# A change to a kernel

A Trainium2 kernel in Tile for eight cores. Each change is traced through the code before it is run; then its result is given, and at the end why.

## The inputs

From the reference program:

~~~python
kernel_name = 'mk_decoder_preln_d1_seqx_r8_e9571b'
~~~

The reference program's inputs, by name, type and shape, before any split over the cores:

~~~text
x: bfloat16 [16, 64, 128]
ctx_768: bfloat16 [16, 64, 96]
L0_attn_Wq: bfloat16 [128, 128]
L0_attn_bq: bfloat16 [128]
L0_attn_Wk: bfloat16 [128, 128]
L0_attn_bk: bfloat16 [128]
L0_attn_Wv: bfloat16 [128, 128]
L0_attn_bv: bfloat16 [128]
L0_attn_Wo: bfloat16 [128, 128]
L0_attn_bo: bfloat16 [128]
L0_xattn_Wq: bfloat16 [128, 512]
L0_xattn_Wk: bfloat16 [96, 512]
L0_xattn_Wv: bfloat16 [96, 512]
L0_xattn_Wo: bfloat16 [512, 128]
L0_xattn_bo: bfloat16 [128]
L0_ffn_gate_w: bfloat16 [128, 8]
L0_ffn_exp_gate: bfloat16 [8, 128, 176]
L0_ffn_exp_up: bfloat16 [8, 128, 176]
L0_ffn_exp_down: bfloat16 [8, 176, 128]
L0_ffn_sh_gate: bfloat16 [2, 128, 176]
L0_ffn_sh_up: bfloat16 [2, 128, 176]
L0_ffn_sh_down: bfloat16 [2, 176, 128]
~~~

## The kernel

This version passes the check below.

~~~python
import numpy as np
import ml_dtypes
from concourse import mybir
import concourse.bass as bass
AF = mybir.ActivationFunctionType
ALU = mybir.AluOpType
AX = mybir.AxisListType
BF = mybir.dt.bfloat16
F32 = mybir.dt.float32
F16 = mybir.dt.float16
I32 = mybir.dt.int32
ALLC = ("core_a", "core_b", "hbm")
def input_shard_spec():
    return {"x": (ALLC, None, None), "ctx_768": (ALLC, None, None)}
def _consts():
    p = np.arange(128)
    ident = np.eye(128, dtype=np.float32)
    dim = p % 8
    inv = 1.0 / 10000.0 ** (2.0 * (dim // 2) / 8.0)
    pos = (p % 64)[None, :]
    ang = inv[:, None] * pos
    cos = np.cos(ang)
    sin = np.sin(ang) * np.where(dim % 2 == 0, -1.0, 1.0)[:, None]
    mask = np.zeros((128, 4, 128), np.float32)
    for j in range(4):
        mask[(p // 8) % 4 == j, j, :] = 1.0
    ones32 = np.zeros((128, 2, 32), np.float32)
    for hp in range(2):
        for i2 in range(2):
            c0 = 16 * i2 + 8 * hp
            ones32[64 * hp:64 * hp + 64, i2, c0:c0 + 8] = 1.0
    bones = np.zeros((128, 128), np.float32)
    bones[:64, :64] = 1.0
    bones[64:, 64:] = 1.0
    ones2 = np.zeros((128, 2), np.float32)
    ones2[:64, 0] = 1.0
    ones2[64:, 1] = 1.0
    bf = ml_dtypes.bfloat16
    cstb = np.concatenate([bones, ones32.reshape(128, 64), mask.reshape(128, 512), ones2], axis=1).astype(bf)
    trig = np.concatenate([cos, sin], axis=1).astype(np.float32)
    return cstb, trig, ident
def kernel(tc, ins, outs):
    nc = tc.nc
    out = outs[0]
    V, S, G, T, Y = nc.vector, nc.scalar, nc.gpsimd, nc.tensor, nc.sync
    cstb_np, trig_np, idf_np = _consts()
    cstb_d = nc.inline_tensor(cstb_np, name="kcstb")
    idf_d = nc.inline_tensor(idf_np, name="kidf")
    trig_d = nc.inline_tensor(trig_np, name="ktrig")
    def after(later, earlier):
        tc.add_manual_dep(later.ins, earlier.ins.name,
                          mybir.DependencyInfo(mybir.DependencyClass.NoSync, mybir.DependencyReason.DATA),
                          reason="order")
    with tc.sbuf_pool(name="sb", bufs=1) as sb, tc.psum_pool(name="ps", bufs=1) as ps:
        def st(shape, dt=BF, name=None, tag=None):
            return sb.tile(list(shape), dt, name=name, tag=tag or name)
        def bank(k, shape, name, n=1):
            return ps.tile(list(shape), F32, name=name, offset=2048 * k)
        x = st([128, 128], BF, "x")
        cstb = st([128, 706], BF, "cstb")
        idf = st([128, 128], F32, "idf")
        trig = st([128, 2, 128], F32, "trig")
        wqk = st([128, 2, 128], BF, "wqk")
        wvo = st([128, 2, 128], BF, "wvo")
        bcol = st([128, 5], BF, "bcol")
        ctx = st([128, 96], BF, "ctx")
        xwq = st([128, 512], BF, "xwq")
        xwk = st([96, 512], BF, "xwk")
        xwv = st([96, 512], BF, "xwv")
        xwo = st([128, 4, 128], BF, "xwo")
        gw = st([128, 8], BF, "gw")
        wg = st([128, 8, 176], BF, "wg")
        wgB = st([128, 8, 64], BF, "wgB")
        wuB = st([128, 8, 64], BF, "wuB")
        wu = st([128, 8, 176], BF, "wu")
        sg = st([128, 2, 176], BF, "sg")
        su = st([128, 2, 176], BF, "su")
        wdA = st([128, 8, 128], BF, "wdA")
        wdB = st([128, 8, 128], BF, "wdB")
        sdn = st([128, 3, 128], BF, "sdn")
        def col(k, src):
            return dict(out=bcol[:, k:k + 1], in_=ins[src][:].unsqueeze(1), allow_slow_non_contiguous=True)
        S.preload_act_table_set("natural_log_exp_and_others")
        Y.dma_start(out=x[:], in_=ins["x"][:].flatten_outer_dims())
        S.dma_start(out=wqk[:, 0, :], in_=ins["L0_attn_Wq"][:])
        Y.dma_start(out=wqk[:, 1, :], in_=ins["L0_attn_Wk"][:])
        S.dma_start(**col(0, "L0_attn_bq"))
        Y.dma_start(**col(1, "L0_attn_bk"))
        Y.dma_start(out=trig[:].rearrange("p a f -> p (a f)"), in_=trig_d[:])
        Y.dma_start(out=cstb[:], in_=cstb_d[:])
        Y.dma_start(out=wvo[:, 0, :], in_=ins["L0_attn_Wv"][:])
        Y.dma_start(out=wvo[:, 1, :], in_=ins["L0_attn_Wo"][:])
        Y.dma_start(out=ctx[:], in_=ins["ctx_768"][:].flatten_outer_dims())
        Y.dma_start(out=xwk[:], in_=ins["L0_xattn_Wk"][:])
        Y.dma_start(out=xwv[:], in_=ins["L0_xattn_Wv"][:])
        Y.dma_start(out=xwq[:], in_=ins["L0_xattn_Wq"][:])
        Y.dma_start(out=xwo[:], in_=ins["L0_xattn_Wo"][:].rearrange("(c p) e -> p c e", p=128))
        Y.dma_start(out=gw[:], in_=ins["L0_ffn_gate_w"][:])
        V32 = st([128, 2, 8, 32], F16, "V32")
        Kbd = st([128, 4, 2, 2, 64], F16, "Kbd")
        Vbd = st([128, 2, 4, 2, 64], F16, "Vbd")
        onef = st([128, 128], F32, "onef")
        isw_t = st([128, 2, 128], BF, "isw")
        cen = st([128, 128], BF, "cen")
        half = st([128, 128], BF, "half")
        avg = st([128, 128], BF, "avg")
        epst = st([128, 1], F32, "epst")
        shift = st([128, 1], F32, "shift")
        m8b = st([128, 8], F32, "m8b")
        ident = isw_t[:, 0, :]
        swap = isw_t[:, 1, :]
        isw = isw_t[:].rearrange("p a f -> p (a f)")
        G.memset(onef[:], 1.0)
        id_i = G.affine_select(out=ident, in_=onef[:], pattern=[[-1, 128]], base=0, channel_multiplier=1,
                        compare_op=ALU.is_equal, fill=0.0)
        wz = st([128, 512], BF, "wz")
        V.memset(avg[:], 1.0 / 128.0)
        V.memset(wz[:], 0.0)
        V.memset(epst[:], 1e-5)
        V.memset(shift[:], -20.0)
        V.memset(Kbd[:], 0.0)
        id2 = ident.rearrange("p (a b) -> p a b", b=2)
        sw2 = swap.rearrange("p (a b) -> p a b", b=2)
        V.tensor_copy(sw2[:, :, 0], id2[:, :, 1])
        sw_i = V.tensor_copy(sw2[:, :, 1], id2[:, :, 0])
        for k, src in ((2, "L0_attn_bv"), (3, "L0_attn_bo"), (4, "L0_xattn_bo")):
            after(G.dma_start(**col(k, src)), id_i)
        after(G.memset(V32[:], 0.0), id_i)
        G.tensor_scalar_add(cen[:], ident, -1.0 / 128.0)
        after(G.memset(Vbd[:], 0.0), id_i)
        G.tensor_scalar_mul(half[:], ident, 0.5)
        for t, v in ((m8b[:], 3.0e38), (wgB[:, :, 48:64], 0.0), (wuB[:, :, 48:64], 0.0), (wdB[:], 0.0)):
            after(G.memset(t, v), id_i)
        Y.dma_start(out=wg[:], in_=ins["L0_ffn_exp_gate"][:].rearrange("e d f -> d e f"))
        Y.dma_start(out=wu[:], in_=ins["L0_ffn_exp_up"][:].rearrange("e d f -> d e f"))
        Y.dma_start(out=sg[:], in_=ins["L0_ffn_sh_gate"][:].rearrange("e d f -> d e f"))
        Y.dma_start(out=su[:], in_=ins["L0_ffn_sh_up"][:].rearrange("e d f -> d e f"))
        ed = ins["L0_ffn_exp_down"]
        Y.dma_start(out=wdA[:], in_=ed[:, 0:128, :].rearrange("e f d -> f e d"))
        Y.dma_start(out=wdB[0:48, 0::2, :], in_=ed[0::2, 128:176, :].rearrange("e f d -> f e d"))
        Y.dma_start(out=wdB[64:112, 1::2, :], in_=ed[1::2, 128:176, :].rearrange("e f d -> f e d"))
        sdf = ins["L0_ffn_sh_down"][:].rearrange("e f d -> (e f) d")
        Y.dma_start(out=sdn[:, 0:2, :], in_=sdf[0:256, :].rearrange("(c f) d -> f c d", f=128))
        Y.dma_start(out=sdn[0:96, 2, :], in_=sdf[256:352, :])
        Y.dma_start(out=idf[:], in_=idf_d[:])
        G.tensor_copy(wgB[:, :, 0:48], wg[:, :, 128:176])
        G.tensor_copy(wuB[:, :, 0:48], wu[:, :, 128:176])
        bones = cstb[:, 0:128]
        ones32 = cstb[:, 128:192].rearrange("p (i c) -> p i c", i=2)
        mask = cstb[:, 192:704].rearrange("p (j s) -> p j s", j=4)
        ones2 = cstb[:, 704:706]
        def bbc(k, n):
            return bcol[:, k:k + 1].to_broadcast([128, n])
        def warm(n, cols, bk, prev):
            d = bank(bk, [128, 512], f"warm{bk}")
            for _ in range(n):
                m = T.matmul(d[:, 0:cols], lhsT=avg[:], rhs=wz[:, 0:cols], start=True, stop=True)
                if prev is not None:
                    after(m, prev)
                prev = m
            return prev
        s6 = st([128, 6], F32, "s6")
        mv = st([128, 2], F32, "mv")
        ln1 = st([128, 1], F32, "ln1")
        r1 = st([128, 1], F32, "r1")
        xn = st([128, 128], F16, "xn")
        xnT = st([128, 128], F16, "xnT")
        after(V.bn_stats(s6[:], x[:]), sw_i)
        V.bn_aggr(mv[:], s6[:])
        S.activation(ln1[:], mv[:, 1:2], AF.Ln, bias=epst[:])
        S.activation(r1[:], ln1[:], AF.Exp, scale=-0.5)
        V.tensor_scalar(xn[:], x[:], mv[:, 0:1], r1[:], ALU.subtract, ALU.mult)
        pw = bank(0, [128, 4, 128], "pw")
        w_i = warm(5, 448, 6, None)
        after(T.matmul(pw[:, 0:2, :], lhsT=wqk[:, 0, :], rhs=isw, start=True, stop=True), w_i)
        pw_i = T.matmul(pw[:, 2:4, :], lhsT=wqk[:, 1, :], rhs=isw, start=True, stop=True)
        wT = st([128, 4, 128], BF, "wT")
        S.copy(wT[:], pw[:])
        pt = bank(2, [128, 128], "pt")
        pt_i = T.matmul(pt[:], lhsT=xn[:], rhs=ident, start=True, stop=True)
        after(pt_i, warm(1, 448, 6, pw_i))
        S.copy(xnT[:], pt[:])
        pqk = bank(3, [128, 4, 128], "pqk")
        bqk = bcol[:, 0:2].unsqueeze(2).to_broadcast([128, 2, 128])
        after(T.matmul(pqk[:, 0::2, :], lhsT=ident, rhs=bqk, start=True, stop=False, skip_group_check=True), pt_i)
        T.matmul(pqk[:, 1::2, :], lhsT=swap, rhs=bqk, start=False, stop=False, skip_group_check=True)
        for k in range(4):
            qk_i = T.matmul(pqk[:, k, :], lhsT=wT[:, k, :], rhs=xnT[:], start=False, stop=True, skip_group_check=True)
        qk4 = pqk[:].rearrange("p (a b) f -> p b a f", b=2)
        t1 = st([128, 2, 128], F16, "t1")
        t2 = st([128, 2, 128], F16, "t2")
        qkr = st([128, 2, 128], F16, "qkr")
        V.tensor_mul(t1[:], qk4[:, 0], trig[:, 0:1, :].to_broadcast([128, 2, 128]))
        V.tensor_mul(t2[:], qk4[:, 1], trig[:, 1:2, :].to_broadcast([128, 2, 128]))
        V.tensor_add(qkr[:], t1[:], t2[:])
        qe = st([128, 4, 128], F16, "qe")
        qe_i = V.tensor_mul(qe[:], qkr[:, 0:1, :].to_broadcast([128, 4, 128]), mask)
        pvo = bank(1, [128, 4, 128], "pvo")
        w_i = warm(1, 128, 6, qk_i)
        after(T.matmul(pvo[:, 0, :], lhsT=wvo[:, 0, :], rhs=ident, start=True, stop=True), w_i)
        T.matmul(pvo[:, 1, :], lhsT=wvo[:, 1, :], rhs=ident, start=True, stop=True)
        T.matmul(pvo[:, 2, :], lhsT=wvo[:, 1, :], rhs=cen[:], start=True, stop=True)
        T.matmul(pvo[:, 3, :], lhsT=x[:], rhs=ident, start=True, stop=True)
        wvoT = st([128, 2, 128], BF, "wvoT")
        woc = st([128, 128], F16, "woc")
        xT = st([128, 128], BF, "xT")
        S.copy(wvoT[:], pvo[:, 0:2, :])
        S.copy(woc[:], pvo[:, 2, :])
        S.copy(xT[:], pvo[:, 3, :])
        pv = bank(2, [128, 2, 128], "pv")
        for hp in range(2):
            for b in range(2):
                T.matmul(pv[64 * hp:64 * hp + 64, b, :], lhsT=bbc(2, 64), rhs=ident,
                         start=(b == 0), stop=False, skip_group_check=True)
        for b in range(2):
            for hp in range(2):
                T.matmul(pv[64 * hp:64 * hp + 64, b, :], lhsT=xnT[:, 64 * b:64 * b + 64], rhs=wvoT[:, 0, :],
                         start=False, stop=True, skip_group_check=True)
        pv5 = pv[:].rearrange("p b (g i h d) -> p b g i h d", g=4, i=2, h=2)
        for hp in range(2):
            for i2 in range(2):
                c0 = 16 * i2 + 8 * hp
                S.copy(V32[64 * hp:64 * hp + 64, :, i2::2, c0:c0 + 8],
                       pv5[64 * hp:64 * hp + 64, :, :, i2, hp, :])
        pctx = bank(0, [96, 128], "pctx")
        T.matmul(pctx[:], lhsT=ctx[:], rhs=ident, start=True, stop=True)
        ctxT = st([96, 128], BF, "ctxT")
        S.copy(ctxT[:], pctx[:])
        kv_i = []
        pk = bank(0, [128, 4, 2, 64], "pk")
        for c in range(4):
            kv_i.append(T.matmul(pk[:, c], lhsT=xwk[:, 128 * c:128 * c + 128], rhs=ctxT[:], start=True, stop=True))
        for hp in range(2):
            after(V.tensor_copy(Kbd[64 * hp:64 * hp + 64, :, :, hp, :], pk[64 * hp:64 * hp + 64]), qe_i)
        pxv = bank(3, [128, 2, 4, 64], "pxv")
        xwv4 = xwv[:].rearrange("p (c h d) -> p c h d", c=4, h=2)
        for b in range(2):
            for hp in range(2):
                kv_i.append(T.matmul(pxv[64 * hp:64 * hp + 64, b], lhsT=ctxT[:, 64 * b:64 * b + 64],
                                     rhs=xwv4[:, :, hp, :], start=True, stop=True))
        xws = st([128, 4], F32, "xws")
        xwoc = st([128, 4, 128], F16, "xwoc")
        yout = st([128, 128], BF, "yout")
        onec = st([128, 1], BF, "onec")
        G.memset(onec[:], 1.0)
        flag = st([1, 1], I32, "flag")
        def submax(sc, k, X):
            sbt = st([128, 128], F32, "smx" + X)
            V.tensor_copy(sbt[:], sc)
            ptr = bank(k, [128, 128], "ptr")
            T.transpose(ptr[:], sbt[:], idf[:])
            mx = st([128, 2], F32, "mx" + X)
            V.reduce_max(mx[:], ptr[:].rearrange("p (h t) -> p h t", h=2), AX.X)
            nm = st([128, 2, 64], BF, "nm" + X)
            V.tensor_scalar_mul(nm[:], mx[:].unsqueeze(2).to_broadcast([128, 2, 64]), -1.0)
            T.matmul(sc, lhsT=nm[:].rearrange("p h t -> p (h t)"), rhs=ident, start=False, stop=True,
                     skip_group_check=True)
        def tail(safe):
            X = "s" if safe else ""
            if safe:
                S.preload_act_table_set("natural_log_exp_and_others")
            P = st([128, 4, 2, 2, 64], BF, "P" + X)
            for gg in range(2):
                sc = bank(4 + 2 * gg, [128, 2, 512], f"sc{gg}")
                for g2 in range(2):
                    g = 2 * gg + g2
                    o4 = sc[:, g2, 0:256].rearrange("p (i b s) -> p i b s", i=2, b=2)
                    for hp in range(2):
                        for b in range(2):
                            sc_i = T.matmul(o4[64 * hp:64 * hp + 64, :, b, :],
                                     lhsT=qkr[32 * g:32 * g + 32, 1, 64 * b:64 * b + 64],
                                     rhs=qe[32 * g:32 * g + 32, hp::2, 64 * b:64 * b + 64],
                                     start=(b == 0), stop=True, skip_group_check=True)
                    if safe:
                        for k in range(2):
                            submax(sc[:, g2, 128 * k:128 * k + 128], 2, X)
                S.activation(P[:, 2 * gg:2 * gg + 2].rearrange("p g i b s -> p g (i b s)"),
                             sc[:, :, 0:256], AF.Exp, scale=8.0 ** -0.5,
                             bias=0.0 if safe else shift[:])
            if not safe:
                for k_i in kv_i:
                    after(k_i, sc_i)
            oz = bank(4, [128, 128], "oz")
            oo = bank(2, [128, 128], "oo")
            for gg in range(2):
                for g in (2 * gg, 2 * gg + 1):
                    for i2 in range(2):
                        oz_i = T.matmul(oz[32 * g:32 * g + 32, :], lhsT=ones32[:, i2, :], rhs=P[:, g, i2],
                                 start=(i2 == 0), stop=(i2 == 1), skip_group_check=True, tile_position=(0, 32 * g))
                for g in (2 * gg, 2 * gg + 1):
                    for b in range(2):
                        for i2 in range(2):
                            after(T.matmul(oo[32 * g:32 * g + 32, 64 * b:64 * b + 64], lhsT=V32[:, b, 2 * g + i2, :],
                                           rhs=P[:, g, i2, b, :], start=(b == 0 and i2 == 0), stop=(i2 == 1),
                                           skip_group_check=True, tile_position=(0, 32 * g)), oz_i)
            lz = st([128, 128], F32, "lz" + X)
            rz = st([128, 128], F32, "rz" + X)
            S.activation(lz[:], oz[:], AF.Ln)
            S.activation(rz[:], lz[:], AF.Exp, scale=-1.0)
            oT = st([128, 128], F16, "oT" + X)
            oT_i = V.tensor_mul(oT[:], oo[:], rz[:])
            pc = bank(1, [128, 128], "pc")
            def add_pc(first, w, r, stop=False):
                return T.matmul(pc[:], lhsT=w, rhs=r, start=first, stop=stop, skip_group_check=True)
            nT_i = [None]
            norm_i = [None]
            def norm(sfx, bk, wb, prev):
                sq = st([128, 128], BF, "sq" + sfx)
                S.activation(sq[:], pc[:], AF.Square)
                pvar = bank(bk, [128, 128], "pvar" + sfx)
                v_i = T.matmul(pvar[:], lhsT=avg[:], rhs=sq[:], start=True, stop=True)
                if not safe:
                    after(v_i, warm(1, 448, wb, prev))
                    norm_i[0] = warm(3, 448, wb, v_i)
                ln = st([128, 128], F32, "ln" + sfx)
                r = st([128, 128], F32, "r" + sfx)
                S.activation(ln[:], pvar[:], AF.Ln, bias=epst[:])
                e = S.activation(r[:], ln[:], AF.Exp, scale=-0.5)
                nT = st([128, 128], F16, "nT" + sfx)
                nT_i[0] = V.tensor_mul(nT[:], pc[:], r[:])
                return nT, e
            add_pc(True, cen[:], xT[:])
            add_pc(False, cen[:], bbc(3, 128))
            pc_i = add_pc(False, woc[:], oT[:], True)
            if not safe:
                for hp in range(2):
                    vb_i = V.tensor_copy(Vbd[64 * hp:64 * hp + 64, :, :, hp, :], pxv[64 * hp:64 * hp + 64])
                    after(vb_i, oT_i)
                zs = bank(0, [128, 24], "zs")
                for b in range(2):
                    for i in range(8):
                        zs_i = T.matmul(zs[64 * b:64 * b + 64, 2 * i:2 * i + 2], lhsT=P[:, i // 2, i % 2, b, :],
                                        rhs=ones2, start=(i == 0), stop=True, skip_group_check=True)
                after(pc_i, warm(1, 384, 7, zs_i))
            xq_i = [None, None]
            n2T, _ = norm("2" + X, 6, 7, pc_i)
            xq = [st([128, 2, 128], F16, f"xq{k}" + X) for k in range(2)]
            for k in range(2):
                pq = bank(3 if k == 0 else 7, [128, 2, 128], f"pq{k}")
                for c2 in range(2):
                    c = 2 * k + c2
                    pq_i = T.matmul(pq[:, c2, :], lhsT=xwq[:, 128 * c:128 * c + 128], rhs=n2T[:], start=True, stop=True)
                    if not safe and c == 0:
                        after(pq_i, norm_i[0])
                if k == 0:
                    xq_i[k] = S.copy(xq[k][:], pq[:])
                else:
                    xq_i[k] = V.tensor_copy(xq[k][:], pq[:])
            w_i = None if safe else warm(1, 224, 2, pq_i)
            xs = [bank(4 + k, [128, 256], f"xs{k}") for k in range(2)]
            xz = [bank(6 + k, [128, 256], f"xz{k}") for k in range(2)]
            xPs = [st([128, 2, 2, 64], BF, f"xP{k}" + X) for k in range(2)]
            for cc in range(2):
                for c2 in range(2):
                    for b in range(2):
                        xs_i = T.matmul(xs[cc][:, 128 * c2 + 64 * b:128 * c2 + 64 * b + 64],
                                        lhsT=Kbd[:, 2 * cc + c2, b].rearrange("p h t -> p (h t)"),
                                        rhs=xq[cc][:, c2, 64 * b:64 * b + 64], start=(c2 == 0 and b == 0), stop=True,
                                        skip_group_check=True)
                        if not safe:
                            after(xs_i, w_i)
                if safe:
                    for k in range(2):
                        submax(xs[cc][:, 128 * k:128 * k + 128], 2, X)
                S.activation(xPs[cc][:].rearrange("p c b s -> p (c b s)"), xs[cc][:], AF.Exp, scale=0.125)
            xoT = [st([128, 2, 128], F16, f"xoT{k}" + X) for k in range(2)]
            w_i = None if safe else warm(1, 288, 2, xs_i)
            for cc in range(2):
                xz_i = T.matmul(xz[cc][:], lhsT=bones, rhs=xPs[cc][:], start=True, stop=True)
                if not safe:
                    after(xz_i, w_i)
            xlz = [st([128, 256], F32, f"xlz{k}" + X) for k in range(2)]
            xrz = [st([128, 256], F32, f"xrz{k}" + X) for k in range(2)]
            for cc in range(2):
                S.activation(xlz[cc][:], xz[cc][:], AF.Ln)
            for cc in range(2):
                xP = xPs[cc]
                xo = bank(2 if cc == 0 else 3, [128, 2, 2, 64], f"xo{cc}")
                for c2 in range(2):
                    for b in range(2):
                        xo_i = T.matmul(xo[:, c2, b, :], lhsT=Vbd[:, b, 2 * cc + c2].rearrange("p h d -> p (h d)"),
                                        rhs=xP[:, c2, b, :], start=True, stop=True)
                        after(xo_i, xz_i)
                S.activation(xrz[cc][:], xlz[cc][:], AF.Exp, scale=-1.0)
                xm_i = V.tensor_mul(xoT[cc][:].rearrange("p c s -> p (c s)"), xo[:].rearrange("p c b s -> p (c b s)"),
                                    xrz[cc][:])
            if not safe:
                for c in range(4):
                    for b in range(2):
                        k = 16 + 2 * c
                        after(T.matmul(zs[64 * b:64 * b + 64, k:k + 2], lhsT=xPs[c // 2][:, c % 2, b, :], rhs=ones2,
                                       start=False, stop=True, skip_group_check=True), xo_i)
            if not safe:
                after(V.reduce_sum(xws[:], xwo[:], AX.X), xq_i[1])
                V.scalar_tensor_tensor(xwoc[:], xws[:].unsqueeze(2).to_broadcast([128, 4, 128]), -1.0 / 128.0,
                                       xwo[:], ALU.mult, ALU.add)
            add_pc(False, cen[:], bbc(4, 128))
            for c in range(4):
                pc_i = add_pc(False, xwoc[:, c, :], xoT[c // 2][:, c % 2, :], c == 3)
            ysum = bank(6, [128, 128], "ysum")
            T.matmul(ysum[:], lhsT=ident, rhs=x[:], start=True, stop=False)
            T.matmul(ysum[:], lhsT=bbc(3, 128), rhs=ident, start=False, stop=False)
            T.matmul(ysum[:], lhsT=bbc(4, 128), rhs=ident, start=False, stop=False)
            T.matmul(ysum[:], lhsT=oT[:], rhs=wvoT[:, 1, :], start=False, stop=False)
            for c in range(4):
                ys_i = T.matmul(ysum[:], lhsT=xoT[c // 2][:, c % 2, :], rhs=xwo[:, c, :], start=False, stop=False)
                after(ys_i, pc_i)
            if not safe:
                zlo = st([128, 24], F32, "zlo")
                zok = st([128, 24], BF, "zok")
                after(V.tensor_single_scalar(zlo[:], zs[:], 1.0e-18, ALU.is_ge), xm_i)
                V.scalar_tensor_tensor(zok[:], zs[:], 1.0e18, zlo[:], ALU.is_le, ALU.mult)
                zc = bank(0, [1, 24], "zc")
                T.matmul(zc[:], lhsT=onec[:], rhs=zok[:], start=True, stop=True)
                zm = st([1, 1], F32, "zm")
                V.tensor_reduce(zm[:], zc[:], AX.X, ALU.add)
                V.tensor_copy(flag[:], zm[:])
            n3T, e3 = norm("3" + X, 4, 5, ys_i)
            tl = S.preload_act_table_set("silu_and_others")
            after(tl, e3)
            pl = bank(5, [128, 8], "pl")
            pl_i = T.matmul(pl[:], lhsT=n3T[:], rhs=gw[:], start=True, stop=True)
            if not safe:
                after(pl_i, norm_i[0])
            lg = st([128, 8], F32, "lg" + X)
            lg2 = st([128, 8], F32, "lg2" + X)
            m8 = st([128, 8], F32, "m8" + X)
            nb = st([128, 1], F32, "nb" + X)
            sel = st([128, 8], F32, "sel" + X)
            th = st([128, 8], F32, "th" + X)
            w = st([128, 8], F32, "w" + X)
            V.tensor_copy(lg[:], pl[:])
            V.max(m8[:], lg[:])
            V.tensor_scalar(nb[:], m8[:, 0:1], m8[:, 1:2], -0.5, ALU.add, ALU.mult)
            V.tensor_copy(m8b[:, 0:2], m8[:, 0:2])
            V.match_replace(lg2[:], m8b[:], lg[:], -3.0e38)
            V.tensor_tensor(sel[:], lg[:], lg2[:], ALU.not_equal)
            th_i = S.activation(th[:], lg[:], AF.Tanh, bias=nb[:])
            V.scalar_tensor_tensor(w[:], th[:], 1.0, sel[:], ALU.add, ALU.mult)
            sgf = sg[:].rearrange("p e f -> p (e f)")
            suf = su[:].rearrange("p e f -> p (e f)")
            for q in range(5):
                e0 = 2 * q
                if q < 4:
                    chunks = [(wg[:, e0, 0:128], wu[:, e0, 0:128]), (wg[:, e0 + 1, 0:128], wu[:, e0 + 1, 0:128]),
                              (wgB[:, e0:e0 + 2, :].rearrange("p e f -> p (e f)"),
                               wuB[:, e0:e0 + 2, :].rearrange("p e f -> p (e f)"))]
                else:
                    chunks = [(sgf[:, 128 * k:min(352, 128 * k + 128)], suf[:, 128 * k:min(352, 128 * k + 128)])
                              for k in range(3)]
                pg = bank(2 if q % 2 == 0 else 3, [128, 3, 128], f"pg{q}")
                pu = bank(7 if q % 2 == 0 else 0, [128, 3, 128], f"pu{q}")
                for dst, idx in ((pg, 0), (pu, 1)):
                    for k, ch in enumerate(chunks):
                        m = 96 if (q == 4 and k == 2) else 128
                        T.matmul(dst[0:m, k, :], lhsT=ch[idx], rhs=n3T[:], start=True, stop=True)
                sl = st([128, 3, 128], BF, f"sl{q}" + X)
                hh = st([128, 3, 128], BF, f"hh{q}" + X)
                parts = [(128, slice(0, 3))] if q < 4 else [(128, slice(0, 2)), (96, slice(2, 3))]
                for m, ks in parts:
                    si = S.activation(sl[0:m, ks, :], pg[0:m, ks, :], AF.Silu)
                    after(si, tl)
                    if q == 0:
                        after(th_i, si)
                    V.tensor_mul(hh[0:m, ks, :], pu[0:m, ks, :], sl[0:m, ks, :])
                if q < 4:
                    ob = bank((4, 5, 1, 4)[q], [128, 2, 128], f"ob{q}")
                    swt = st([128, 2, 128], BF, f"sw{q}" + X)
                    for k in range(2):
                        e = e0 + k
                        T.matmul(ob[:, k, :], lhsT=hh[:, k, :], rhs=wdA[:, e, :], start=True, stop=False)
                        T.matmul(ob[:, k, :], lhsT=hh[:, 2, :], rhs=wdB[:, e, :], start=False, stop=True)
                    for k in range(2):
                        we = w[:, e0 + k:e0 + k + 1]
                        if k == 0 or q in (1, 3):
                            S.activation(swt[:, k, :], ob[:, k, :], AF.Copy, scale=we)
                        else:
                            V.tensor_scalar_mul(swt[:, k, :], ob[:, k, :], we)
                    for k in range(2):
                        T.matmul(ysum[:], lhsT=half[:], rhs=swt[:, k, :], start=False, stop=False)
                else:
                    for k in range(3):
                        m = 96 if k == 2 else 128
                        T.matmul(ysum[:], lhsT=hh[0:m, k, :], rhs=sdn[0:m, k, :], start=False, stop=(k == 2))
            S.copy(yout[:], ysum[:])
        tail(False)
        rv = nc.values_load(flag[0:1, 0:1])
        with tc.If(rv < 3072):
            tail(True)
        every = st([128, 8, 128], BF, "every")
        with tc.collective(replica_groups=[list(range(8))], shared_outs=[every[:]], sems=1) as cc:
            (recv,) = cc.sems
            cc.remote_dma_broadcast_einops(every[:].rearrange("p b f -> p (b f)"), yout[:], remote_sem=recv, repeat="R (a b) f -> S (R a) (b f)", sizes={"b": 8})
            cc.wait_inc(recv, 16, acquire=[every[:]])
        Y.dma_start(out=out[:].flatten_outer_dims().rearrange("(p b) f -> p b f", b=8), in_=every[:])
~~~

## The check

Each version is built for the chip and then run in the instruction-level simulator with its race detector on. The run must end, and the outputs must be finite and agree with the reference within bounds. A version can fail by a data race, a semaphore race, a deadlock, NaN or inf, wrong values, a read of memory that it has not written, or a refusal by the build. The simulator fills memory that was never written with NaN and refuses most reads of bytes that still belong to an earlier tile. Tile gives a tile its slot at its first write; tiles of one tag take their slots in the order in which the code first writes them, while other ready work may be reordered; a deadlock over slots is found when the kernel is built.

## Change 1, to the kernel above

~~~diff
--- before.py
+++ after.py
@@ -73,8 +73,8 @@
         wgB = st([128, 8, 64], BF, "wgB")
         wuB = st([128, 8, 64], BF, "wuB")
         wu = st([128, 8, 176], BF, "wu")
-        sg = st([128, 2, 176], BF, "sg")
-        su = st([128, 2, 176], BF, "su")
+        sg = st([128, 384], BF, "sg")
+        su = st([128, 384], BF, "su")
         wdA = st([128, 8, 128], BF, "wdA")
         wdB = st([128, 8, 128], BF, "wdB")
         sdn = st([128, 3, 128], BF, "sdn")
@@ -95,7 +95,6 @@
         Y.dma_start(out=xwv[:], in_=ins["L0_xattn_Wv"][:])
         Y.dma_start(out=xwq[:], in_=ins["L0_xattn_Wq"][:])
         Y.dma_start(out=xwo[:], in_=ins["L0_xattn_Wo"][:].rearrange("(c p) e -> p c e", p=128))
-        Y.dma_start(out=gw[:], in_=ins["L0_ffn_gate_w"][:])
         V32 = st([128, 2, 8, 32], F16, "V32")
         Kbd = st([128, 4, 2, 2, 64], F16, "Kbd")
         Vbd = st([128, 2, 4, 2, 64], F16, "Vbd")
@@ -105,7 +104,7 @@
         half = st([128, 128], BF, "half")
         avg = st([128, 128], BF, "avg")
         epst = st([128, 1], F32, "epst")
-        shift = st([128, 1], F32, "shift")
+        shift = st([128, 256], BF, "shift")
         m8b = st([128, 8], F32, "m8b")
         ident = isw_t[:, 0, :]
         swap = isw_t[:, 1, :]
@@ -117,7 +116,13 @@
         V.memset(avg[:], 1.0 / 128.0)
         V.memset(wz[:], 0.0)
         V.memset(epst[:], 1e-5)
-        V.memset(shift[:], -20.0)
+        eh = float(np.float32(1e-5).astype(ml_dtypes.bfloat16))
+        el = float(np.float32(1e-5 - eh).astype(ml_dtypes.bfloat16))
+        erow = st([1, 3, 128], BF, "erow")
+        V.memset(erow[:, 0, :], eh)
+        V.memset(erow[:, 1, :], el)
+        V.memset(erow[:, 2, :], 1.0)
+        V.memset(shift[:], -56.5)
         V.memset(Kbd[:], 0.0)
         id2 = ident.rearrange("p (a b) -> p a b", b=2)
         sw2 = swap.rearrange("p (a b) -> p a b", b=2)
@@ -125,16 +130,19 @@
         sw_i = V.tensor_copy(sw2[:, :, 1], id2[:, :, 0])
         for k, src in ((2, "L0_attn_bv"), (3, "L0_attn_bo"), (4, "L0_xattn_bo")):
             after(G.dma_start(**col(k, src)), id_i)
+        after(G.dma_start(out=gw[:], in_=ins["L0_ffn_gate_w"][:]), id_i)
+        after(G.dma_start(out=idf[:], in_=idf_d[:]), id_i)
         after(G.memset(V32[:], 0.0), id_i)
         G.tensor_scalar_add(cen[:], ident, -1.0 / 128.0)
         after(G.memset(Vbd[:], 0.0), id_i)
         G.tensor_scalar_mul(half[:], ident, 0.5)
-        for t, v in ((m8b[:], 3.0e38), (wgB[:, :, 48:64], 0.0), (wuB[:, :, 48:64], 0.0), (wdB[:], 0.0)):
+        for t, v in ((m8b[:], 3.0e38), (wgB[:, :, 48:64], 0.0), (wuB[:, :, 48:64], 0.0), (sg[:, 352:384], 0.0), (su[:, 352:384], 0.0),
+                     (wdB[:], 0.0)):
             after(G.memset(t, v), id_i)
         Y.dma_start(out=wg[:], in_=ins["L0_ffn_exp_gate"][:].rearrange("e d f -> d e f"))
         Y.dma_start(out=wu[:], in_=ins["L0_ffn_exp_up"][:].rearrange("e d f -> d e f"))
-        Y.dma_start(out=sg[:], in_=ins["L0_ffn_sh_gate"][:].rearrange("e d f -> d e f"))
-        Y.dma_start(out=su[:], in_=ins["L0_ffn_sh_up"][:].rearrange("e d f -> d e f"))
+        Y.dma_start(out=sg[:, 0:352].rearrange("p (e f) -> p e f", e=2), in_=ins["L0_ffn_sh_gate"][:].rearrange("e d f -> d e f"))
+        Y.dma_start(out=su[:, 0:352].rearrange("p (e f) -> p e f", e=2), in_=ins["L0_ffn_sh_up"][:].rearrange("e d f -> d e f"))
         ed = ins["L0_ffn_exp_down"]
         Y.dma_start(out=wdA[:], in_=ed[:, 0:128, :].rearrange("e f d -> f e d"))
         Y.dma_start(out=wdB[0:48, 0::2, :], in_=ed[0::2, 128:176, :].rearrange("e f d -> f e d"))
@@ -142,7 +150,6 @@
         sdf = ins["L0_ffn_sh_down"][:].rearrange("e f d -> (e f) d")
         Y.dma_start(out=sdn[:, 0:2, :], in_=sdf[0:256, :].rearrange("(c f) d -> f c d", f=128))
         Y.dma_start(out=sdn[0:96, 2, :], in_=sdf[256:352, :])
-        Y.dma_start(out=idf[:], in_=idf_d[:])
         G.tensor_copy(wgB[:, :, 0:48], wg[:, :, 128:176])
         G.tensor_copy(wuB[:, :, 0:48], wu[:, :, 128:176])
         bones = cstb[:, 0:128]
@@ -264,19 +271,21 @@
                 sc = bank(4 + 2 * gg, [128, 2, 512], f"sc{gg}")
                 for g2 in range(2):
                     g = 2 * gg + g2
+                    if not safe:
+                        T.matmul(sc[:, g2, 0:256], lhsT=avg[:], rhs=shift[:], start=True, stop=False,
+                                 skip_group_check=True)
                     o4 = sc[:, g2, 0:256].rearrange("p (i b s) -> p i b s", i=2, b=2)
                     for hp in range(2):
                         for b in range(2):
                             sc_i = T.matmul(o4[64 * hp:64 * hp + 64, :, b, :],
                                      lhsT=qkr[32 * g:32 * g + 32, 1, 64 * b:64 * b + 64],
                                      rhs=qe[32 * g:32 * g + 32, hp::2, 64 * b:64 * b + 64],
-                                     start=(b == 0), stop=True, skip_group_check=True)
+                                     start=(safe and b == 0), stop=True, skip_group_check=True)
                     if safe:
                         for k in range(2):
                             submax(sc[:, g2, 128 * k:128 * k + 128], 2, X)
                 S.activation(P[:, 2 * gg:2 * gg + 2].rearrange("p g i b s -> p g (i b s)"),
-                             sc[:, :, 0:256], AF.Exp, scale=8.0 ** -0.5,
-                             bias=0.0 if safe else shift[:])
+                             sc[:, :, 0:256], AF.Exp, scale=8.0 ** -0.5)
             if not safe:
                 for k_i in kv_i:
                     after(k_i, sc_i)
@@ -293,10 +302,9 @@
                             after(T.matmul(oo[32 * g:32 * g + 32, 64 * b:64 * b + 64], lhsT=V32[:, b, 2 * g + i2, :],
                                            rhs=P[:, g, i2, b, :], start=(b == 0 and i2 == 0), stop=(i2 == 1),
                                            skip_group_check=True, tile_position=(0, 32 * g)), oz_i)
-            lz = st([128, 128], F32, "lz" + X)
             rz = st([128, 128], F32, "rz" + X)
-            S.activation(lz[:], oz[:], AF.Ln)
-            S.activation(rz[:], lz[:], AF.Exp, scale=-1.0)
+            S.activation(oz[:], oz[:], AF.Ln)
+            S.activation(rz[:], oz[:], AF.Exp, scale=-1.0)
             oT = st([128, 128], F16, "oT" + X)
             oT_i = V.tensor_mul(oT[:], oo[:], rz[:])
             pc = bank(1, [128, 128], "pc")
@@ -304,18 +312,22 @@
                 return T.matmul(pc[:], lhsT=w, rhs=r, start=first, stop=stop, skip_group_check=True)
             nT_i = [None]
             norm_i = [None]
+            norm_v = [None]
             def norm(sfx, bk, wb, prev):
                 sq = st([128, 128], BF, "sq" + sfx)
                 S.activation(sq[:], pc[:], AF.Square)
                 pvar = bank(bk, [128, 128], "pvar" + sfx)
-                v_i = T.matmul(pvar[:], lhsT=avg[:], rhs=sq[:], start=True, stop=True)
+                for k in range(2):
+                    T.matmul(pvar[:], lhsT=erow[:, 2, :], rhs=erow[:, k, :], start=(k == 0), stop=False,
+                             skip_group_check=True)
+                v_i = T.matmul(pvar[:], lhsT=avg[:], rhs=sq[:], start=False, stop=True, skip_group_check=True)
+                norm_v[0] = v_i
                 if not safe:
                     after(v_i, warm(1, 448, wb, prev))
                     norm_i[0] = warm(3, 448, wb, v_i)
-                ln = st([128, 128], F32, "ln" + sfx)
                 r = st([128, 128], F32, "r" + sfx)
-                S.activation(ln[:], pvar[:], AF.Ln, bias=epst[:])
-                e = S.activation(r[:], ln[:], AF.Exp, scale=-0.5)
+                S.activation(pvar[:], pvar[:], AF.Ln)
+                e = S.activation(r[:], pvar[:], AF.Exp, scale=-0.5)
                 nT = st([128, 128], F16, "nT" + sfx)
                 nT_i[0] = V.tensor_mul(nT[:], pc[:], r[:])
                 return nT, e
@@ -369,10 +381,9 @@
                 xz_i = T.matmul(xz[cc][:], lhsT=bones, rhs=xPs[cc][:], start=True, stop=True)
                 if not safe:
                     after(xz_i, w_i)
-            xlz = [st([128, 256], F32, f"xlz{k}" + X) for k in range(2)]
             xrz = [st([128, 256], F32, f"xrz{k}" + X) for k in range(2)]
             for cc in range(2):
-                S.activation(xlz[cc][:], xz[cc][:], AF.Ln)
+                S.activation(xz[cc][:], xz[cc][:], AF.Ln)
             for cc in range(2):
                 xP = xPs[cc]
                 xo = bank(2 if cc == 0 else 3, [128, 2, 2, 64], f"xo{cc}")
@@ -381,7 +392,7 @@
                         xo_i = T.matmul(xo[:, c2, b, :], lhsT=Vbd[:, b, 2 * cc + c2].rearrange("p h d -> p (h d)"),
                                         rhs=xP[:, c2, b, :], start=True, stop=True)
                         after(xo_i, xz_i)
-                S.activation(xrz[cc][:], xlz[cc][:], AF.Exp, scale=-1.0)
+                S.activation(xrz[cc][:], xz[cc][:], AF.Exp, scale=-1.0)
                 xm_i = V.tensor_mul(xoT[cc][:].rearrange("p c s -> p (c s)"), xo[:].rearrange("p c b s -> p (c b s)"),
                                     xrz[cc][:])
             if not safe:
@@ -410,15 +421,16 @@
                 zok = st([128, 24], BF, "zok")
                 after(V.tensor_single_scalar(zlo[:], zs[:], 1.0e-18, ALU.is_ge), xm_i)
                 V.scalar_tensor_tensor(zok[:], zs[:], 1.0e18, zlo[:], ALU.is_le, ALU.mult)
+            n3T, e3 = norm("3" + X, 4, 5, ys_i)
+            if not safe:
                 zc = bank(0, [1, 24], "zc")
-                T.matmul(zc[:], lhsT=onec[:], rhs=zok[:], start=True, stop=True)
+                after(T.matmul(zc[:], lhsT=onec[:], rhs=zok[:], start=True, stop=True), norm_v[0])
                 zm = st([1, 1], F32, "zm")
                 V.tensor_reduce(zm[:], zc[:], AX.X, ALU.add)
                 V.tensor_copy(flag[:], zm[:])
-            n3T, e3 = norm("3" + X, 4, 5, ys_i)
             tl = S.preload_act_table_set("silu_and_others")
             after(tl, e3)
-            pl = bank(5, [128, 8], "pl")
+            pl = bank(4, [128, 8], "pl")
             pl_i = T.matmul(pl[:], lhsT=n3T[:], rhs=gw[:], start=True, stop=True)
             if not safe:
                 after(pl_i, norm_i[0])
@@ -435,53 +447,83 @@
             V.tensor_copy(m8b[:, 0:2], m8[:, 0:2])
             V.match_replace(lg2[:], m8b[:], lg[:], -3.0e38)
             V.tensor_tensor(sel[:], lg[:], lg2[:], ALU.not_equal)
-            th_i = S.activation(th[:], lg[:], AF.Tanh, bias=nb[:])
-            V.scalar_tensor_tensor(w[:], th[:], 1.0, sel[:], ALU.add, ALU.mult)
-            sgf = sg[:].rearrange("p e f -> p (e f)")
-            suf = su[:].rearrange("p e f -> p (e f)")
-            for q in range(5):
-                e0 = 2 * q
-                if q < 4:
-                    chunks = [(wg[:, e0, 0:128], wu[:, e0, 0:128]), (wg[:, e0 + 1, 0:128], wu[:, e0 + 1, 0:128]),
-                              (wgB[:, e0:e0 + 2, :].rearrange("p e f -> p (e f)"),
-                               wuB[:, e0:e0 + 2, :].rearrange("p e f -> p (e f)"))]
+            def quad(t, e):
+                return t[:, e:e + 2, :].rearrange("p e f -> p (e f)")
+            chunks = [([wg[:, e, 0:128], wg[:, e + 1, 0:128], quad(wgB, e)],
+                       [wu[:, e, 0:128], wu[:, e + 1, 0:128], quad(wuB, e)]) for e in range(0, 8, 2)]
+            chunks.append(([sg[:, 128 * k:128 * k + 128] for k in range(3)],
+                           [su[:, 128 * k:128 * k + 128] for k in range(3)]))
+            pg = [None] * 5
+            pu = [None] * 5
+            ob = [None] * 8
+            sl = [st([128, 3, 128], BF, f"sl{q}" + X) for q in range(5)]
+            hh = [st([128, 3, 128], BF, f"hh{q}" + X) for q in range(5)]
+            swt = [st([128, 128], BF, f"sw{e}" + X) for e in range(8)]
+            last = {"pe": pl_i, "act": tl, "dve": None}
+            def seq(eng, i):
+                if last[eng] is not None:
+                    after(i, last[eng])
+                last[eng] = i
+                return i
+            def gate(q):
+                pg[q] = bank((2, 3, 5)[q % 3], [128, 3, 128], f"pg{q}")
+                for k in range(3):
+                    seq("pe", T.matmul(pg[q][:, k, :], lhsT=chunks[q][0][k], rhs=n3T[:], start=True, stop=True))
+                if q == 1:
+                    seq("act", S.activation(th[:], lg[:], AF.Tanh, bias=nb[:]))
+                    V.scalar_tensor_tensor(w[:], th[:], 1.0, sel[:], ALU.add, ALU.mult)
+                seq("act", S.activation(sl[q][:], pg[q][:], AF.Silu))
+            def up(q):
+                pu[q] = bank((7, 0, 1)[q % 3], [128, 3, 128], f"pu{q}")
+                for k in range(3):
+                    seq("pe", T.matmul(pu[q][:, k, :], lhsT=chunks[q][1][k], rhs=n3T[:], start=True, stop=True))
+                seq("dve", V.tensor_mul(hh[q][:], pu[q][:], sl[q][:]))
+            def down(q):
+                for k in range(2):
+                    e = 2 * q + k
+                    ob[e] = ps.tile([128, 128], F32, name=f"ob{e}", offset=2048 * 4 + 512 * (e % 4))
+                    seq("pe", T.matmul(ob[e][:], lhsT=hh[q][:, k, :], rhs=wdA[:, e, :], start=True, stop=False,
+                                       skip_group_check=True))
+                    seq("pe", T.matmul(ob[e][:], lhsT=hh[q][:, 2, :], rhs=wdB[:, e, :], start=False, stop=True,
+                                       skip_group_check=True))
+            def scaled(e, eng):
+                we = w[:, e:e + 1]
+                if eng == "act":
+                    seq("act", S.activation(swt[e][:], ob[e][:], AF.Copy, scale=we))
                 else:
-                    chunks = [(sgf[:, 128 * k:min(352, 128 * k + 128)], suf[:, 128 * k:min(352, 128 * k + 128)])
-                              for k in range(3)]
-                pg = bank(2 if q % 2 == 0 else 3, [128, 3, 128], f"pg{q}")
-                pu = bank(7 if q % 2 == 0 else 0, [128, 3, 128], f"pu{q}")
-                for dst, idx in ((pg, 0), (pu, 1)):
-                    for k, ch in enumerate(chunks):
-                        m = 96 if (q == 4 and k == 2) else 128
-                        T.matmul(dst[0:m, k, :], lhsT=ch[idx], rhs=n3T[:], start=True, stop=True)
-                sl = st([128, 3, 128], BF, f"sl{q}" + X)
-                hh = st([128, 3, 128], BF, f"hh{q}" + X)
-                parts = [(128, slice(0, 3))] if q < 4 else [(128, slice(0, 2)), (96, slice(2, 3))]
-                for m, ks in parts:
-                    si = S.activation(sl[0:m, ks, :], pg[0:m, ks, :], AF.Silu)
-                    after(si, tl)
-                    if q == 0:
-                        after(th_i, si)
-                    V.tensor_mul(hh[0:m, ks, :], pu[0:m, ks, :], sl[0:m, ks, :])
-                if q < 4:
-                    ob = bank((4, 5, 1, 4)[q], [128, 2, 128], f"ob{q}")
-                    swt = st([128, 2, 128], BF, f"sw{q}" + X)
-                    for k in range(2):
-                        e = e0 + k
-                        T.matmul(ob[:, k, :], lhsT=hh[:, k, :], rhs=wdA[:, e, :], start=True, stop=False)
-                        T.matmul(ob[:, k, :], lhsT=hh[:, 2, :], rhs=wdB[:, e, :], start=False, stop=True)
-                    for k in range(2):
-                        we = w[:, e0 + k:e0 + k + 1]
-                        if k == 0 or q in (1, 3):
-                            S.activation(swt[:, k, :], ob[:, k, :], AF.Copy, scale=we)
-                        else:
-                            V.tensor_scalar_mul(swt[:, k, :], ob[:, k, :], we)
-                    for k in range(2):
-                        T.matmul(ysum[:], lhsT=half[:], rhs=swt[:, k, :], start=False, stop=False)
-                else:
-                    for k in range(3):
-                        m = 96 if k == 2 else 128
-                        T.matmul(ysum[:], lhsT=hh[0:m, k, :], rhs=sdn[0:m, k, :], start=False, stop=(k == 2))
+                    seq("dve", V.tensor_scalar_mul(swt[e][:], ob[e][:], we))
+            def total(e, stop=False):
+                seq("pe", T.matmul(ysum[:], lhsT=half[:], rhs=swt[e][:], start=False, stop=stop))
+            for q in range(3):
+                gate(q)
+                up(q)
+            gate(3)
+            up(3)
+            gate(4)
+            down(0)
+            up(4)
+            down(1)
+            scaled(0, "act")
+            scaled(1, "act")
+            down(2)
+            scaled(2, "act")
+            scaled(3, "act")
+            total(0)
+            total(1)
+            down(3)
+            scaled(4, "act")
+            scaled(5, "act")
+            scaled(6, "dve")
+            scaled(7, "dve")
+            total(2)
+            total(3)
+            for k in range(3):
+                m = 96 if k == 2 else 128
+                seq("pe", T.matmul(ysum[:], lhsT=hh[4][0:m, k, :], rhs=sdn[0:m, k, :], start=False, stop=False))
+            total(4)
+            total(6)
+            total(5)
+            total(7, True)
             S.copy(yout[:], ysum[:])
         tail(False)
         rv = nc.values_load(flag[0:1, 0:1])
~~~

### Trace

1. The diff, in order.
 - `sg`, `su` become [128, 384].
 - The `gw` and `idf` loads move from Y to G.
 - `shift` becomes [128, 256] BF at -56.5.
 - New `erow` [1, 3, 128].
 - Columns 352:384 of `sg`, `su` are zeroed.
 - `sc` gets a shift matmul (banks 4 to 7).
 - `oz`, `pvar`, `xz` take Ln in place.
 - `pvar` is seeded with eps by two matmuls.
 - The `zc` block moves behind norm 3.
 - `pl` moves to bank 4.
 - The FFN loop is rewritten: `pg` in banks 2, 3, 5; `pu` in 7, 0, 1; eight `ob` tiles in bank 4 at 512-byte offsets.

2. `sg` and `su`. The DMA fills 0:352 through a (e=2, f=176) view, and 2*176 = 352. G zeroes 352:384. Chunk k=2 reads 256:384, all written. The padded 32 rows of `pg4` and `pu4` are 0, Silu gives 0, and `hh[4]` is finite. The final product uses `hh[4][0:96, 2, :]` with `sdn[0:96, 2, :]`, so the unwritten rows 96:128 of `sdn` chunk 2 stay unread.

3. `gw` and `idf` on G. Both are plain same-dtype copies, as before on Y; the Trainium skill's DMA page lets GpSimd issue plain copies. Their readers, `pl` and `T.transpose(ptr[:], sbt[:], idf[:])`, come later in the code, so Tile orders them.

4. Shift matmul. `avg` is 1/128 and 128 rows of -56.5 sum to -56.5; 56.5 = 113/2 is exact in bf16. Times 8**-0.5 this is -19.98, against the old bias of -20. A common factor leaves the softmax unchanged, and the 1e-18 and 1e18 limits barely move. Do the score matmuls add to it? `start=True` covers 128 partitions and 256 columns of bank `sc[:, g2]`. The four score matmuls use `start=(safe and b == 0)`, false here, over the same columns, so all accumulate. For safe, no shift matmul exists and b == 0 starts as before. `T` is in order, and both write one tile, so the order holds.

5. `erow`. It has three writers, V memsets of eh, el and 1.0, each [1, 128]. A K=1 matmul gives eh, the next adds el, then `avg` adds the mean of squares with `start=False`. The first has `start=(k == 0)`. The sum is 1e-5 to bf16-pair precision plus variance, equal to the old bias. A warm matmul between them writes bank 7 or 5, not 6 or 4, so no bits are cleared.

6. Can the seed of `pvar3`, which needs only constants, seize bank 4 before `sc0`, `oz` or `xs0` and lock the kernel? `T.matmul(ysum[:], lhsT=ident, rhs=x[:], start=True, ...)` in the earlier version is equally ready from the start and sits in bank 6 behind `sc1`, `pvar2` and `xz0`. The allocator therefore already has to place overlapping offsets in code order, and `pvar3` comes after `xs0` in that order.

7. In-place Ln. ScalarE may read and write fp32 PSUM. `oz`, `pvar` and `xz` are wholly written before: `oz` by four column tiles of 32 partitions, `xz` by one 256-column matmul. The Exp reads the same tile, a tracked dependency. No remaining line names `lz`, `ln` or `xlz`.

8. `zc` in bank 0 follows `zs`, whose last reader is `zok`. Its edge runs behind `norm_v[0]`, which is set inside norm 3, called just above. `pu1` in bank 0 waits for `V.tensor_reduce(zm[:], zc[:], ...)`, which needs nothing later on PE. `flag` is still written before `values_load`.

9. FFN order on PE: gate0, up0, gate1, up1, gate2, up2, gate3, up3, gate4, down0, up4, down1, down2, total0, total1, down3, total2, total3, shared, total4, 6, 5, 7. Bank reuse: pg3 (2) waits Silu 0; pu3 (7) waits the product hh0; pg4 (3) waits Silu 1; pu4 is (7,0,1)[1] = 0 and waits hh1; pu2 (1) waits the last `pc` read, in norm 3. ACT order: tl, Silu 0, Tanh, Silu 1 to 4, scaled 0 to 5. Tanh needs only `lg` and `nb`. DVE: hh0 to hh4, scaled 6, 7. Each wait points backward in these lists.

10. `ob` values. e=0 and e=4 use byte 8192, e=1 and 5 8704, e=2 and 6 9216, e=3 and 7 9728. Each `start=True` clears the bits of the whole bank, but `seq("pe", ...)` finishes each pair wdA, wdB before the next start, so no open group loses its bits. ob4 waits scaled 0, ob5 scaled 1, ob6 scaled 2, ob7 scaled 3.

11. Do two engines meet in bank 4? down1 writes ob2, ob3 while scaled 0 reads ob0 on ACT; near the end scaled 5 on ACT and scaled 6 on DVE both read there. The Trainium skill's PSUM page counts any two engines in one bank and quadrant as a collision, reads included. The printed edges do not order these pairs. Tile, however, pads a PSUM tile to one bank and states that two live tiles never share a bank; padded, ob1 (8704 to 10752) overlaps ob0, so its first write waits for the release of ob0 after scaled 0. The printed lines do not show how an explicit sub-bank offset meets this padding, so the collision stays possible, not certain.

12. With that padding, does a cycle appear? ob1 waits scaled 0, ob2 scaled 1, ob3 scaled 2, ob4 scaled 3, ob5 scaled 4, ob6 scaled 5, ob7 scaled 6. scaled 0 to 5 follow Silu 4 on ACT and need only their own `ob` and `w`; scaled 6 follows hh4, whose `pu4` needs only down0 before it on PE. None waits for a later PE instruction, so no deadlock.

13. Totals. All eight `swt` and three shared chunks enter `ysum`, with stop on total 7. `half` times (tanh + 1) matches the earlier weights.

14. Forecast. Values, initialisation and order close. The riskiest new access is the read of ob0 by `S.activation(swt[e][:], ob[e][:], AF.Copy, scale=we)` beside PE writes of ob2 in bank 4. It closes by Tile's one-bank padding and whole-bank exclusivity; if sub-bank offsets escape that, a bank conflict is the first failure. A pass is somewhat more likely.

Verdict before the run: it passes the check (chance of passing: 60 in 100).

### Result

The version was refused by the build.

~~~text
AssertionError: offset=8704 for "ob1" in pool "ps" must be at least 0 and a multiple of 2048, the PSUM bank size
~~~

## Why change 1 failed

Another version passed the same check. Against the failing version:

~~~diff
--- before.py
+++ after.py
@@ -474,35 +474,38 @@
                     V.scalar_tensor_tensor(w[:], th[:], 1.0, sel[:], ALU.add, ALU.mult)
                 seq("act", S.activation(sl[q][:], pg[q][:], AF.Silu))
             def up(q):
-                pu[q] = bank((7, 0, 1)[q % 3], [128, 3, 128], f"pu{q}")
+                pu[q] = bank((7, 0)[q % 2], [128, 3, 128], f"pu{q}")
                 for k in range(3):
                     seq("pe", T.matmul(pu[q][:, k, :], lhsT=chunks[q][1][k], rhs=n3T[:], start=True, stop=True))
                 seq("dve", V.tensor_mul(hh[q][:], pu[q][:], sl[q][:]))
             def down(q):
+                o = bank((4, 1, 2, 5)[q], [128, 2, 128], f"ob{q}")
                 for k in range(2):
                     e = 2 * q + k
-                    ob[e] = ps.tile([128, 128], F32, name=f"ob{e}", offset=2048 * 4 + 512 * (e % 4))
-                    seq("pe", T.matmul(ob[e][:], lhsT=hh[q][:, k, :], rhs=wdA[:, e, :], start=True, stop=False,
+                    ob[e] = o[:, k, :]
+                    seq("pe", T.matmul(ob[e], lhsT=hh[q][:, k, :], rhs=wdA[:, e, :], start=True, stop=False,
                                        skip_group_check=True))
-                    seq("pe", T.matmul(ob[e][:], lhsT=hh[q][:, 2, :], rhs=wdB[:, e, :], start=False, stop=True,
+                    seq("pe", T.matmul(ob[e], lhsT=hh[q][:, 2, :], rhs=wdB[:, e, :], start=False, stop=True,
                                        skip_group_check=True))
             def scaled(e, eng):
                 we = w[:, e:e + 1]
                 if eng == "act":
-                    seq("act", S.activation(swt[e][:], ob[e][:], AF.Copy, scale=we))
+                    seq("act", S.activation(swt[e][:], ob[e], AF.Copy, scale=we))
                 else:
-                    seq("dve", V.tensor_scalar_mul(swt[e][:], ob[e][:], we))
+                    seq("dve", V.tensor_scalar_mul(swt[e][:], ob[e], we))
             def total(e, stop=False):
                 seq("pe", T.matmul(ysum[:], lhsT=half[:], rhs=swt[e][:], start=False, stop=stop))
-            for q in range(3):
+            for q in range(2):
                 gate(q)
                 up(q)
+            gate(2)
             gate(3)
-            up(3)
+            up(2)
             gate(4)
             down(0)
+            up(3)
+            down(1)
             up(4)
-            down(1)
             scaled(0, "act")
             scaled(1, "act")
             down(2)
~~~

The message names `ob1` and its offset 8704. The deciding line is in `down`: `ob[e] = ps.tile([128, 128], F32, name=f"ob{e}", offset=2048 * 4 + 512 * (e % 4))`. For e = 0 the offset is 8192 = 4 * 2048, which is legal. For e = 1 it is 8192 + 512 = 8704, and 8704 = 4 * 2048 + 512 is no multiple of 2048, so the builder asserts. By the same arithmetic e = 2, 3, 5, 6 and 7 are also illegal (9216, 9728, 8704, 9216, 9728); only e = 0 and e = 4 are legal.

The rule, that an explicit offset in pool `ps` must be at least 0 and a multiple of the 2048-byte bank, comes from the message. Every other PSUM tile goes through `bank(k, ...)`, whose `offset=2048 * k` satisfies it.

The repair replaces the eight quarter-bank tiles by `o = bank((4, 1, 2, 5)[q], [128, 2, 128], f"ob{q}")` and takes `ob[e] = o[:, k, :]`, a slice of a tile at a bank boundary. That removes the illegal offsets rather than hiding them. Moving `pu` to `bank((7, 0)[q % 2], ...)` takes `pu2` out of bank 1, which `ob1` now uses; the new order of gates and ups goes with that rotation.

On a chip. The build refuses this version, so no program exists and nothing reaches a chip.

The trace in hindsight. Step 10 computed the failing numbers, "e=1 and 5 8704", and used them only to ask about accumulation bits and which later `ob` tile waits for which reader. Step 11 noted that the printed lines do not show how "an explicit sub-bank offset" meets the one-bank padding, yet supposed that an offset of 8704 is placed and padded "(8704 to 10752)". A one-bank tile starting there would straddle banks 4 and 5, which should have raised the question whether the builder accepts it. Step 12 built on that placement, and step 14 closed the risk by "Tile's one-bank padding".

The printed sign was that the passing kernel gives every PSUM tile `offset=2048 * k`, while this `ps.tile` call is the only one with a 512-byte term. The exact assertion is not printed before the message, but PSUM padded to one bank makes a start inside a bank suspect. Step 11's collision in bank 4 is not run; in the passing version the four `ob` tiles sit in separate banks 4, 1, 2 and 5.

To carry over. When a change places PSUM tiles by explicit offset instead of the kernel's bank helper, compute each offset modulo 2048 before reasoning about collisions or order; to share a bank, slice one tile that starts on a bank boundary.
